# A change to a kernel

A Trainium2 kernel in Tile. Each change is traced through the code before it is run; then its result is given, and at the end why.

## The inputs

From the reference program:

~~~python
kernel_name = 'mk_conv_preact_d2_conv_nchw512_ad2af8'
~~~

The reference program's inputs, by name, type and shape:

~~~text
x: float32 [8, 512, 32, 32]
L0_conv_cv1_w: float32 [512, 512, 1, 1]
L0_conv_cv1_bn: float32 [4, 512]
L0_conv_cv2_w: float32 [512, 1024, 1, 1]
L0_conv_cv2_bn: float32 [4, 512]
L0_conv_m_cv1_w: float32 [2, 256, 256, 3, 3]
L0_conv_m_cv1_bn: float32 [2, 4, 256]
L0_conv_m_qkv_w: float32 [2, 768, 256, 1, 1]
L0_conv_m_rw: float32 [2, 1, 4, 64, 1, 32]
L0_conv_m_rh: float32 [2, 1, 4, 64, 32, 1]
L0_conv_m_cv2_w: float32 [2, 256, 256, 1, 1]
L0_conv_m_cv2_bn: float32 [2, 4, 256]
L1_conv_dw_w: float32 [512, 1, 3, 3]
L1_conv_dw_b: float32 [512]
L1_conv_bn1_g: float32 [512]
L1_conv_bn1_b: float32 [512]
L1_conv_bn1_m: float32 [512]
L1_conv_bn1_v: float32 [512]
L1_conv_pw_w: float32 [512, 512, 1, 1]
L1_conv_pw_b: float32 [512]
L1_conv_bn2_g: float32 [512]
L1_conv_bn2_b: float32 [512]
L1_conv_bn2_m: float32 [512]
L1_conv_bn2_v: float32 [512]
~~~

## The kernel

This version passes the check below. Parts that the changes do not touch are left out, as marked.

~~~python
from contextlib import ExitStack
import concourse.bass as bass
import concourse.tile as tile
from concourse import mybir
from concourse._compat import with_exitstack
from concourse.masks import make_identity
F32 = mybir.dt.float32
AF = mybir.ActivationFunctionType
ALU = mybir.AluOpType
AX = mybir.AxisListType
P = 128
B, C, F = 8, 512, 32
HW = F * F
KC = C // P
C2 = 256
HEADS, HD = 4, 64
GROUP = 16
NBN = 24
BN0, BN1, BN2, BN3, BN4, BN5 = 0, 4, 8, 12, 16, 20
V_BN, V_AB, V_DW, V_RW, V_RH = 0, 96, 104, 140, 268
V_N = 396
LIMIT = 1e20
PITCH = F // 4 + 1
NWORK = 11
NRING = 4
class InOrder:
    def __init__(self, tc, engine):
        self.tc, self.engine, self.last = tc, engine, None
    def __getattr__(self, name):
        method = getattr(self.engine, name)
        def call(*args, **kwargs):
            made = method(*args, **kwargs)
            if self.last is not None:
                how = mybir.DependencyInfo(
                    mybir.DependencyClass.NoSync, mybir.DependencyReason.DATA
                )
                self.tc.add_manual_dep(made.ins, self.last, how, reason="in_order")
            self.last = made.ins.name
            return made
        return call
class Engines:
    def __init__(self, tc):
        nc = tc.nc
        self.tensor, self.vector = InOrder(tc, nc.tensor), InOrder(tc, nc.vector)
        self.scalar, self.sync = InOrder(tc, nc.scalar), InOrder(tc, nc.sync)
        self.gpsimd = nc.gpsimd
@with_exitstack
def fast_kernel(
# ... lines 49 to 61 left out
):
    nc = Engines(tc)
    const = ctx.enter_context(tc.tile_pool(name="const", bufs=1))
    workp = ctx.enter_context(tc.tile_pool(name="work", bufs=NWORK))
    ringp = ctx.enter_context(tc.tile_pool(name="ring", bufs=NRING))
    dram = ctx.enter_context(tc.tile_pool(name="dram", bufs=1, space=bass.MemoryType.DRAM))
    small = ctx.enter_context(tc.tile_pool(name="small", bufs=4))
    ps_big = ctx.enter_context(tc.tile_pool(name="ps_big", bufs=2, space=bass.MemoryType.PSUM))
    ps_acc = ctx.enter_context(tc.tile_pool(name="ps_acc", bufs=3, space=bass.MemoryType.PSUM))
    ps_mm = ctx.enter_context(tc.tile_pool(name="ps_mm", bufs=1, space=bass.MemoryType.PSUM))
    def const_tile(shape, name):
        return const.tile(shape, F32, tag=name, name=name)
    def work_tile(name):
        return workp.tile([P, HW], F32, tag="work", name=name)
    def big_tile(name):
        return ps_big.tile([P, 2, 512], F32, tag="big", name=name)
    def bank_tile(name):
        return ps_acc.tile([P, 512], F32, tag="acc", name=name)
    pt = [const_tile([P, HW], f"pt{c}") for c in range(KC)]
    x_all = const_tile([P, KC, HW], "xt")
    xt = [x_all[:, c, :] for c in range(KC)]
    h_all = const_tile([P, KC, HW], "ht")
    ht = [h_all[:, c, :] for c in range(KC)]
    def load_chunk(dst, b, c):
        nc.sync.dma_start(dst[c], x[b, c * P : (c + 1) * P, :])
    def load(dst, b):
        for c in range(KC):
            load_chunk(dst, b, c)
# ... lines 90 to 93 left out
    nc.scalar.dma_start(g_sb, gmat)
    w1_sb = const_tile([P, KC, C], "w1_sb")
    nc.scalar.dma_start(w1_sb, w1)
    wm2_sb = const_tile([P, 2, 2, C2], "wm2_sb")
    wpw_sb = const_tile([P, KC, C], "wpw_sb")
    y0 = const_tile([P, 2, HW], "y0")
    yp = [const_tile([P, 4, 2, F, PITCH], f"yp{l}") for l in range(2)]
    z = const_tile([P, 2, HW], "z")
    qy = const_tile([P, 2, HW], "qy")
    kr = const_tile([P, 2, HW], "kr")
    vt = const_tile([P, HW // P, C2], "vt")
    u_dram = [
        [dram.tile([P, 2, 4, 2, P], F32, tag=f"u{l}_{i}", name=f"u{l}") for i in range(6)]
        for l in range(2)
    ]
    raw = [[t.rearrange("p a b -> p (a b)")[:, : 6 * C2] for t in (qy, kr, vt)]]
    spare = h_all.rearrange("p a b -> p (a b)")
    raw.append([spare[:, i * 6 * C2 : (i + 1) * 6 * C2] for i in range(2)])
    raw[1].append(x_all.rearrange("p a b -> p (a b)")[:, : 6 * C2])
    def load_raw(l, dy):
        nc.sync.dma_start(raw[l][dy], wm1[:, l, 3 * dy : 3 * dy + 3])
    for dy in range(3):
        load_raw(0, dy)
    ones = const_tile([P, 32], "ones")
    nc.gpsimd.memset(ones, 1.0)
    rng = const_tile([P, B * 2 * HEADS], "rng")
    rng_used = [0]
    mhalf = const_tile([P, NBN], "mhalf")
    nc.gpsimd.memset(mhalf, -0.5)
    for t in yp:
        nc.gpsimd.memset(t, 0.0)
    bn = v_sb[:, V_BN : V_BN + 4 * NBN].rearrange("p (f n) -> p f n", n=NBN)
    sc = const_tile([P, NBN], "sc")
    bi = const_tile([P, NBN], "bi")
    nc.vector.tensor_scalar(sc[:, :BN4], bn[:, 3, :BN4], 1e-3, None, ALU.add)
    nc.vector.tensor_scalar(sc[:, BN4:], bn[:, 3, BN4:], 1e-5, None, ALU.add)
    nc.gpsimd.tensor_tensor(sc, sc, mhalf, ALU.pow)
    nc.vector.tensor_tensor(sc, sc, bn[:, 0, :], ALU.mult)
    nc.vector.tensor_tensor(bi, bn[:, 2, :], sc, ALU.mult)
    nc.vector.tensor_tensor(bi, bn[:, 1, :], bi, ALU.subtract)
    ab = const_tile([P, 8], "ab")
    nc.vector.tensor_tensor(ab, v_sb[:, V_AB : V_AB + 8], sc[:, BN4:], ALU.mult)
    nc.vector.tensor_tensor(bi[:, BN4:], bi[:, BN4:], ab, ALU.add)
    sc12 = const_tile([P, 4], "sc12")
    nc.vector.tensor_scalar(sc12, sc[:, BN2 : BN2 + 4], -1.0 / 12.0, None, ALU.mult)
    dw = v_sb[:, V_DW : V_DW + 9 * KC].rearrange("p (c t) -> p c t", t=9)
    rw = v_sb[:, V_RW : V_RW + 4 * F].rearrange("p (l m w) -> p l m w", l=2, w=F)
    rh = v_sb[:, V_RH : V_RH + 4 * F].rearrange("p (l m h) -> p l m h", l=2, h=F)
    def act(o, i, func, n):
        nc.scalar.activation(o, i, func, bias=bi[:, n : n + 1], scale=sc[:, n : n + 1])
    def img(ap):
        return ap.rearrange("p (h w) -> p h w", w=F)
    def flat(ps):
        return ps.rearrange("p n f -> p (n f)")
    def by_phase(ap):
        return ap.rearrange("p (h t r) -> p r h t", t=F // 4, r=4)
    def phases(ap):
        return ap.rearrange("p (r h t) -> p r h t", h=F, t=F // 4)
    def rows(ap):
        return ap.rearrange("p (q t) -> p q t", t=F // 4)
    def inner(t, m):
        return t[:, :, m, :, : F // 4]
    def kc2(ap):
        return ap.rearrange("p (m c) -> p m c", m=2)
    def pump(bg, n=1):
        for _ in range(min(n, len(bg))):
            piece = bg.pop(0)
            if piece is None:
                return
            piece()
    def flush(bg):
        while bg:
            pump(bg, len(bg))
    PAIRS = ((1, 2), (3, 4), (0, 5))
    def transform_weights(l):
        tt, stt = nc.vector.tensor_tensor, nc.vector.scalar_tensor_tensor
        planes = {}
        def halves(t):
            return kc2(t[:, : 2 * C2]), kc2(t[:, 2 * C2 :])
        def along_rows(j, dy):
            g = [kc2(raw[l][dy][:, 2 * C2 * t : 2 * C2 * (t + 1)]) for t in range(3)]
            t = planes[j, dy] = work_tile("uplane")
            p, q = halves(t)
            if j == 2:
                nc.scalar.mul(p, g[0], 1.5)
                nc.scalar.mul(q, g[2], 6.0)
                return
            a, _ = halves(work_tile("wtmp"))
            if j == 0:
                tt(a, g[0], g[2], ALU.add)
                tt(p, a, g[1], ALU.add)
                tt(q, a, g[1], ALU.subtract)
            else:
                stt(a, g[2], 4.0, g[0], ALU.mult, ALU.add)
                stt(p, g[1], 2.0, a, ALU.mult, ALU.add)
                stt(q, g[1], -2.0, a, ALU.mult, ALU.add)
        def store(j, c, t):
            for m in range(2):
                src = t.rearrange("p (i m x) -> p i m x", i=2, m=2)[:, :, m]
                dst = u_dram[l][2 * j + m][:, :, c].rearrange("p i k o -> p i (k o)")
                nc.sync.dma_start(dst, src)
        def inner_rows(j):
            t = work_tile("ucomp")
            tt(t, planes[j, 0], planes[j, 2], ALU.add)
            u = work_tile("ucomp")
            tt(u, t, planes[j, 1], ALU.add)
            store(j, 1, u)
            tt(t, t, planes[j, 1], ALU.subtract)
            store(j, 2, t)
        def outer_rows(j):
            for c, dy in ((0, 0), (3, 2)):
                t = planes.pop((j, dy))
                nc.scalar.mul(t, t, 2.0)
                store(j, c, t)
        work = []
        for j in range(3):
            work += [lambda j=j, dy=dy: along_rows(j, dy) for dy in range(3)]
            work += [lambda j=j: inner_rows(j), lambda j=j: outer_rows(j)]
        return work
    def ring_sources():
        for b in range(B):
            for l in range(2):
                for i in range(6):
                    yield u_dram[l][i].rearrange("p a b c d -> p (a b c d)"), 2048
                yield wqkv[:, l].rearrange("p k o -> p (k o)"), 1536
            for m in range(KC):
                yield w2[:, :, m * P : (m + 1) * P], 1024
# ... lines 221 to 223 left out
    def ring_load(n=1):
        for _ in range(n):
            if len(sources) <= held[0]:
                held[1] += bool(held[0])
                continue
            src = sources.pop(0)
            t = ringp.tile([P, 2048], F32, tag="ring", name="wring")
            o = t[:, : src[1]]
            if src[1] == 1024:
                o = o.rearrange("p (k o) -> p k o", o=P)
            nc.sync.dma_start(o, src[0])
            ring.append(t)
    class Weights:
        def __enter__(self):
            return ring.pop(0)
        def __exit__(self, *_):
            ring_load()
    def group_norm(src, dst, chunks):
        n = len(chunks)
        mv = small.tile([P, n, 2], F32, tag=f"mv{n}", name="mv", bufs=2)
        gm, rs, nb = (
            small.tile([P, n], F32, tag=f"{t}{n}", name=t, bufs=2) for t in ("gm", "rs", "nb")
        )
        def stats(i, c):
            st = small.tile([P, 2, 6], F32, tag="st", name="st")
            for h in range(2):
                nc.vector.bn_stats(st[:, h, :], src[c][:, h * 512 : (h + 1) * 512])
            nc.vector.bn_aggr(mv[:, i, :], st)
        d = small.tile([P, n], F32, tag=f"d{n}", name="d", bufs=2)
        def means():
            pm = ps_mm.tile([P, 512], F32, tag="mm", name="pm")
            nc.tensor.matmul(pm[:, :n], g_sb, mv[:, :, 0], start=True, stop=True)
            nc.vector.tensor_copy(gm, pm[:, :n])
            nc.vector.tensor_tensor(d, mv[:, :, 0], gm, ALU.subtract)
            nc.vector.tensor_tensor(d, d, d, ALU.mult)
            nc.vector.tensor_tensor(d, d, mv[:, :, 1], ALU.add)
        def deviations():
            pv = ps_mm.tile([P, 512], F32, tag="mm", name="pv")
            nc.tensor.matmul(pv[:, :n], g_sb, d, start=True, stop=True)
            nc.vector.tensor_scalar(rs, pv[:, :n], 1e-5, None, ALU.add)
            nc.gpsimd.tensor_tensor(rs, rs, mhalf[:, :n], ALU.pow)
            nc.vector.scalar_tensor_tensor(nb, gm, -1.0, rs, ALU.mult, ALU.mult)
        def apply(i, c):
            nc.scalar.activation(
                dst(c), src[c], AF.Identity, bias=nb[:, i : i + 1], scale=rs[:, i : i + 1]
            )
        work = [lambda i=i, c=c: stats(i, c) for i, c in enumerate(chunks)]
        work += [means, deviations]
        work += [lambda i=i, c=c: apply(i, c) for i, c in enumerate(chunks)]
        return work
    def layer1_front():
        norm = {}
        def normed(c):
            norm[c] = work_tile("xn")
            return norm[c]
        gn = [group_norm(xt, normed, chunks) for chunks in ((0, 1), (2, 3))]
        def before(c):
            gn[c // 2][4 + c % 2]()
            nc.scalar.mul(ht[c], norm[c], dw[:, c, 4:5])
        def tap(c, t):
            dst, src = img(ht[c]), img(norm[c])
            dy, dx = t // 3 - 1, t % 3 - 1
            o = dst[:, max(0, -dy) : F - max(0, dy), max(0, -dx) : F - max(0, dx)]
            i = src[:, max(0, dy) : F - max(0, -dy), max(0, dx) : F - max(0, -dx)]
            nc.vector.scalar_tensor_tensor(o, i, dw[:, c, t : t + 1], o, ALU.mult, ALU.add)
        def relu(c):
            norm.pop(c)
            act(ht[c], ht[c], AF.Relu, BN4 + c)
        def prune(c):
            keep = small.tile([P, 1], F32, tag="keep", name="keep")
            nc.vector.tensor_reduce(keep, ht[c], AX.X, ALU.max)
            nc.vector.tensor_scalar(keep, keep, 4.0, None, ALU.is_ge)
            nc.gpsimd.tensor_scalar(ht[c], ht[c], keep, 1.0, ALU.mult, ALU.mult)
        taps = []
        for c in range(KC):
            taps += [lambda c=c, t=t: tap(c, t) for t in range(9) if t != 4]
            taps[-1] = lambda c=c, last=taps[-1]: (last(), relu(c))
            if c:
                taps.insert(9 * c, lambda c=c: prune(c - 1))
        taps.append(lambda: prune(KC - 1))
        return gn[0][:4], gn[1][:4], [lambda c=c: before(c) for c in range(KC)], taps
    def layer1_back(b):
        box = {}
        def half(m, n):
            ps = bank_tile("ps_pw")
            for k in range(KC):
                nc.tensor.matmul(
                    ps,
                    wpw_sb[:, k, m * P : (m + 1) * P],
                    ht[k][:, n * 512 : (n + 1) * 512],
                    start=(k == 0),
                    stop=(k == KC - 1),
                )
            if n == 0:
                box[m] = work_tile("pw")
            act(box[m][:, n * 512 : (n + 1) * 512], ps, AF.Relu, BN5 + m)
        def finish(m):
            w = box.pop(m)
            keep = small.tile([P, 1], F32, tag="keep2", name="keep2")
            nc.vector.tensor_reduce(keep, w, AX.X, ALU.max)
            nc.vector.tensor_scalar(keep, keep, 1e-3, None, ALU.is_ge)
            nc.vector.scalar_tensor_tensor(xt[m], w, keep, xt[m], ALU.mult, ALU.add)
            nc.sync.dma_start(out[b, m * P : (m + 1) * P, :], xt[m])
        halves = [lambda m=m, n=n: half(m, n) for m in range(KC) for n in range(2)]
        return halves, [lambda m=m: finish(m) for m in range(KC)]
    def cv1():
        open_ = {}
        def first(m, ks):
            if m not in open_:
                open_[m] = big_tile("ps_cv1")
            ps = open_[m]
            for k in ks:
                for n in range(2):
                    nc.tensor.matmul(
                        ps[:, n, :],
                        w1_sb[:, k, m * P : (m + 1) * P],
                        pt[k][:, n * 512 : (n + 1) * 512],
                        start=(k == 0),
                        stop=(k == KC - 1),
                    )
            if ks[-1] == KC - 1:
                act(inner(yp[0], m - 2), by_phase(flat(ps)), AF.Silu, BN0 + m)
        def half(m, n):
            ps = bank_tile("ps_y0")
            for k in range(KC):
                nc.tensor.matmul(
                    ps,
                    w1_sb[:, k, m * P : (m + 1) * P],
                    pt[k][:, n * 512 : (n + 1) * 512],
                    start=(k == 0),
                    stop=(k == KC - 1),
                )
            dst = phases(y0[:, m, :])[:, :, n * 16 : n * 16 + 16]
            act(dst, by_phase(ps), AF.Silu, BN0 + m)
        return (
            [lambda m=m, ks=ks: first(m, ks) for m in (2, 3) for ks in ((0, 1), (2, 3))],
            [lambda m=m, n=n: half(m, n) for m in range(2) for n in range(2)],
        )
    def conv3(l, fill, early, ends_work):
# ... lines 363 to 365 left out
        def tap(r, off):
            n = 2 * F * PITCH
            a = yf[:, r * n + off : (r + 1) * n + off]
            return a.rearrange("p (q t) -> p q t", t=PITCH)[:, :, :n8]
        d = [tap(3, -1), tap(0, 0), tap(1, 0), tap(2, 0), tap(3, 0), tap(0, 1)]
        keep = {}
        def temps():
            t = work_tile("vtmp")
            return rows(t[:, :512]), rows(t[:, 512:])
        comps = [t.rearrange("p a b -> p (a b)") for t in (kr, vt, qy)]
        def component(j, c):
            return comps[j][:, c * 512 : (c + 1) * 512]
        def along_rows(j):
# ... lines 379 to 392 left out
            else:
                c, e = keep.pop("ce")
                g, h = temps()
                tt(g, d[0], d[2], ALU.subtract)
# ... lines 397 to 400 left out
        def across_rows(j, pair):
            x = pair.rearrange("p (q i y t) -> p q i y t", q=4, y=2, t=n8)
            o = [component(j, c).rearrange("p (q i t) -> p q i t", q=4, t=n8) for c in range(4)]
            tt(o[1], x[:, :, :, 0], x[:, :, :, 1], ALU.add)
            tt(o[2], x[:, :, :, 1], x[:, :, :, 0], ALU.subtract)
            last = F // 2 - 1
            tt(o[0][:, :, 1:], x[:, :, :last, 1], x[:, :, 1:, 1], ALU.subtract)
            nc.scalar.mul(o[0][:, :, 0], x[:, :, 0, 1], -1.0)
            tt(o[3][:, :, :last], x[:, :, :last, 0], x[:, :, 1:, 0], ALU.subtract)
            nc.scalar.copy(o[3][:, :, last], x[:, :, last, 0])
        def products(j):
            ps = big_tile("ps_c3")
            place = {1: 0, 0: 1, 2: 2, 3: 3}
            with Weights() as wt:
                u = wt.rearrange("p (i c k o) -> p i c k o", i=2, c=4, k=2)
                for c in (1, 2, 0, 3):
                    for i in range(2):
                        at = place[c] * 256 + i * P
                        for k in range(2):
                            nc.tensor.matmul(
                                flat(ps)[:, at : at + P],
                                u[:, i, c, k, :],
                                component(j, c)[:, (2 * i + k) * P : (2 * i + k + 1) * P],
                                start=(k == 0),
                                stop=(k == 1),
                            )
            return [rows(flat(ps)[:, place[c] * 256 : (place[c] + 1) * 256]) for c in range(4)]
        def rows_back(ms, dst):
            c1 = rows(work_tile("c1")[:, :256])
            nc.scalar.copy(c1, ms[1])
            o = dst.rearrange("p (q y t) -> p q y t", y=2, t=n8)
            even, odd = o[:, :, 0], o[:, :, 1]
            tt(even, ms[2], c1, ALU.add)
            tt(odd, c1, ms[2], ALU.subtract)
            tt(even, ms[0], even, ALU.add)
            tt(odd, odd, ms[3], ALU.subtract)
        inner_planes = [work_tile("mid") for _ in range(2)]
        outer_planes = [work_tile("mid") for _ in range(2)]
        ys = []
        def along_back(m):
            ab = inner_planes[m].rearrange("p (j i n) -> p j i n", j=2, i=2)
            sd, y = work_tile("sd"), work_tile("y")
            tt(sd[:, :512].rearrange("p (j n) -> p j n", j=2), ab[:, :, 0], ab[:, :, 1], ALU.add)
            tt(
                sd[:, 512:].rearrange("p (j n) -> p j n", j=2),
                ab[:, :, 0],
                ab[:, :, 1],
                ALU.subtract,
            )
            su, uu, dd, vv = (sd[:, i * 256 : (i + 1) * 256] for i in range(4))
            y4 = y.rearrange("p (r n) -> p r n", r=4)
            stt(y4[:, 0], uu, -0.25, su, ALU.mult, ALU.add)
            stt(y4[:, 3], vv, -2.0, dd, ALU.mult, ALU.add)
            stt(y4[:, 1], vv, -0.5, dd, ALU.mult, ALU.add)
            tt(y4[:, 2], su, uu, ALU.subtract)
            ys.append(y)
        def close(m, ms):
            pc = outer_planes[m][:, :512]
            rows_back(ms, pc)
            ends = ys[m].rearrange("p (r n) -> p r n", r=4)[:, 0:4:3]
            tt(ends, ends, pc.rearrange("p (r n) -> p r n", r=2), ALU.subtract)
            n = 2 * l + m
            nc.scalar.activation(
                z[:, m, :],
                ys[m],
                AF.Silu,
                bias=bi[:, BN2 + n : BN2 + n + 1],
                scale=sc12[:, n : n + 1],
            )
        across_rows(0, along_rows(0))
        pump(fill, early)
        across_rows(1, along_rows(1))
        pair = along_rows(2)
        rows_back(products(0), inner_planes[0][:, :512])
        across_rows(2, pair)
        rows_back(products(0), inner_planes[1][:, :512])
        rows_back(products(1), inner_planes[0][:, 512:])
        along_back(0)
        rows_back(products(1), inner_planes[1][:, 512:])
        pump(ends_work)
        along_back(1)
        ms = products(2)
        pump(ends_work)
        close(0, ms)
        ms = products(2)
        flush(fill)
        close(1, ms)
        flush(ends_work)
    def qkv(l, bg, counts):
        counts = list(counts)
        with Weights() as wt:
            w = wt[:, : 6 * C2].rearrange("p (k o) -> p k o", k=2)
            def products(ms):
                tiles = [big_tile("ps_qk") for _ in ms]
                for k in range(2):
                    for m, ps in zip(ms, tiles):
                        for n in range(2):
                            nc.tensor.matmul(
                                ps[:, n, :],
                                w[:, k, m * P : (m + 1) * P],
                                z[:, k, n * 512 : (n + 1) * 512],
                                start=(k == 0),
                                stop=(k == 1),
                            )
                return tiles
            pump(bg, counts.pop(0))
            for m, ps in enumerate(products((2, 3))):
                kk = phases(kr[:, m, :])
                full = [P, 4, F, F // 4]
                col = rw[:, l, m, :].rearrange("p (t r) -> p r t", r=4)
                row = rh[:, l, m, :].unsqueeze(1).unsqueeze(3)
                nc.vector.tensor_tensor(
                    kk, phases(flat(ps)), col.unsqueeze(2).to_broadcast(full), ALU.add
                )
                nc.gpsimd.tensor_tensor(kk, kk, row.to_broadcast(full), ALU.add)
                pump(bg, counts.pop(0))
            for g in range(2):
                ps = ps_big.tile([P, 4, C2], F32, tag="big", name="ps_v")
                for j in range(4):
                    jt = 4 * g + j
                    for k in range(2):
                        nc.tensor.matmul(
                            ps[:, j, :],
                            z[:, k, jt * P : (jt + 1) * P],
                            w[:, k, 2 * C2 : 3 * C2],
                            start=(k == 0),
                            stop=(k == 1),
                        )
                nc.scalar.copy(vt[:, 4 * g : 4 * g + 4, :], ps)
                pump(bg, counts.pop(0))
            for m in range(2):
                (ps,) = products((m,))
                nc.scalar.copy(qy[:, m, :], flat(ps))
                pump(bg, counts.pop(0))
    def attention(bg, when, tail):
        last = HW // P - 1
        steps = [(m, ih, jt) for m in range(2) for ih in range(2) for jt in range(HW // P)]
        es, sm, accs, rs = {}, {}, {}, {}
        quarters = [(r, c) for c in range(2) for r in range(2)]
        def half(r):
            return slice(r * HD, (r + 1) * HD)
        def scores(s):
            m, ih, jt = steps[s]
            ps = big_tile("ps_s")
            for a, c in quarters:
                j = jt * P + c * HD
                nc.tensor.matmul(
                    ps[half(c), a, :],
                    kr[half(a), m, j : j + HD],
                    qy[half(a), m, ih * 512 : (ih + 1) * 512],
                    start=True,
                    stop=True,
                )
            e = work_tile("e").rearrange("p (a n) -> p a n", a=2)
            nc.scalar.activation(flat(e), flat(ps), AF.Exp, scale=HD ** -0.5)
            es[s] = e
            if jt == 1:
                sm[m, ih] = work_tile("sum").rearrange("p (a n) -> p a n", a=2)
                nc.vector.tensor_tensor(flat(sm[m, ih]), flat(es[s - 1]), flat(e), ALU.add)
            elif jt:
                t = flat(sm[m, ih])
                nc.vector.tensor_tensor(t, t, flat(e), ALU.add)
        def values(s):
            m, ih, jt = steps[s]
            if jt == 0:
                accs[m, ih] = [bank_tile(f"ps_av{r}") for r in range(2)]
            e = es.pop(s)
            for r, a in quarters:
                h = 2 * m + a
                nc.tensor.matmul(
                    accs[m, ih][r][half(a), :],
                    vt[half(r), jt, h * HD : (h + 1) * HD],
                    e[half(r), a, :],
                    start=(jt == 0),
                    stop=(jt == last),
                )
            if jt == last:
                lo, hi = accs.pop((m, ih))
                part = work_tile("part")[:, :512]
                nc.scalar.copy(part, hi)
                zz = z[:, m, ih * 512 : (ih + 1) * 512]
                nc.vector.tensor_tensor(zz, lo, part, ALU.add)
        def sums(m):
            dn = ps_mm.tile([P, 512], F32, tag="mm", name="ps_dn")
            for i in range(4):
                t = sm[m, i // 2]
                nc.tensor.matmul(
                    dn[32 * i : 32 * (i + 1), :], ones, t[:, i % 2, :], start=True, stop=True
                )
            n = rng_used[0]
            rng_used[0] += 2
            r = work_tile("r")
            nc.scalar.activation(r[:, 512:], dn, AF.Copy, accum_out=rng[:, n : n + 1])
            def part(q):
                c = slice(q * 128, (q + 1) * 128)
                nc.vector.reciprocal(r[:, c], dn[:, c])
            def spread():
                wide = rs[m] = work_tile("rw")
                for i in range(4):
                    for h in range(2):
                        at = (i % 2) * HD + 32 * h
                        nc.scalar.dma_start(
                            wide[at : at + 32, (i // 2) * 512 : (i // 2 + 1) * 512],
                            r[32 * i : 32 * (i + 1), :512],
                        )
            def check():
                nc.scalar.activation(
                    r[:, 512:], r[:, :512], AF.Copy, accum_out=rng[:, n + 1 : n + 2]
                )
            return [lambda q=q: part(q) for q in range(4)], spread, check
        def scale(m):
            nc.vector.tensor_tensor(z[:, m, :], z[:, m, :], rs.pop(m), ALU.mult)
        for s in range(len(steps) + 2):
            if s < len(steps):
                scores(s)
            if s >= 2:
                values(s - 2)
            if s == 19:
                parts, spread, check = sums(0)
            if 20 <= s < 24:
                parts[s - 20]()
            if s == 25:
                spread()
                check()
            if s == 29:
                scale(0)
            if s in when:
                pump(bg)
        flush(bg)
        tail[0]()
        parts, spread, check = sums(1)
        for part in parts:
            part()
        spread()
        tail[1]()
        scale(1)
        check()
    def cv2m(l):
        for n in range(2):
            for m in range(2):
                ps = bank_tile("ps_m2")
                for k in range(2):
                    nc.tensor.matmul(
                        ps,
                        wm2_sb[:, l, k, m * P : (m + 1) * P],
                        z[:, k, n * 512 : (n + 1) * 512],
                        start=(k == 0),
                        stop=(k == 1),
                    )
                t = work_tile("m2")[:, :512]
                act(t, ps, AF.Silu, BN3 + 2 * l + m)
                r = slice(2 * n, 2 * n + 2)
                dst = inner(yp[1], m) if l == 0 else phases(qy[:, m, :])
                nc.vector.tensor_tensor(dst[:, r], phases(t), inner(yp[l], m)[:, r], ALU.add)
    def cv2():
        open_ = {}
        def rhs(k, n):
            i, m = k // 2, k % 2
            if i in (1, 2):
                return yp[i - 1][:, 2 * n : 2 * n + 2, m, :, : F // 4]
            return (y0 if i == 0 else qy)[:, m, n * 512 : (n + 1) * 512]
        def products(m, ks):
            if m not in open_:
                open_[m] = big_tile("ps_cv2"), ring.pop(0)
            ps, wt = open_[m]
            w = wt[:, : 2 * KC * P].rearrange("p (k o) -> p k o", o=P)
            for k in ks:
                for n in range(2):
                    nc.tensor.matmul(
                        ps[:, n, :],
                        w[:, k, :],
                        rhs(k, n),
                        start=(k == 0),
                        stop=(k == 2 * KC - 1),
                    )
        def finish(m):
            ps, _ = open_.pop(m)
            ring_load()
            t = work_tile("c2")
            act(by_phase(t), phases(flat(ps)), AF.Silu, BN1 + m)
            nc.vector.tensor_tensor(xt[m], t, xt[m], ALU.add)
        return products, finish
    gn = group_norm(pt, lambda c: pt[c], range(KC))
    flush(gn)
    flush(transform_weights(0))
    ring_load(NRING)
    nc.sync.dma_start(wm2_sb, wm2)
    nc.sync.dma_start(wpw_sb, wpw)
    QUIET = (5, 8, 11, 14, 17, 18, 24, 26, 27, 28, 30, 31, 32, 33)
    halves, finishes, taps, before, late = [], [], [], [], []
    for b in range(B):
        first, y0_work = cv1()
        pump(first)
        pump(taps, 2)
        pump(late)
        pump(first)
        pump(taps, 2)
        pump(late)
        pump(before)
        pump(first)
        pump(taps, 2)
        pump(before)
        pump(first)
        pump(taps, 3)
        pump(y0_work, 2)
        conv3(0, y0_work, 1, [])
        if b == 0:
            for dy in range(3):
                load_raw(1, dy)
            taps = transform_weights(1)
        elif b + 1 < B:
            load(pt, b + 1)
        qkv(0, taps, (4, 2, 2, 2, 2, 2, 2))
        attention(taps, QUIET, (lambda: pump(halves), lambda: pump(halves, 2)))
        pump(finishes)
        if b == 0:
            held[0] = 0
            ring_load(held[1])
            load(pt, b + 1)
        cv2m(0)
        pump(halves, 2)
        conv3(1, halves, 1, finishes)
        load(xt, b)
        stats = group_norm(pt, lambda c: pt[c], range(KC)) if b + 1 < B else []
        qkv(1, [], (0,) * 7)
        products, finish = cv2()
        attention(
            stats[:KC],
            (6, 10, 14, 17),
            (lambda: products(0, (0, 1)), lambda: (products(0, (2, 3, 4, 5)), products(1, (0,)))),
        )
        stats = stats[KC:]
        cv2m(1)
        early, late, before, taps = layer1_front()
        products(1, (1, 2, 3))
        pump(stats)
        products(1, (4, 5))
        pump(stats)
        products(0, (6, 7))
        finish(0)
        pump(early)
        products(1, (6, 7))
        finish(1)
        pump(early)
        pump(stats, 2)
        products(2, (0, 1, 2))
        pump(early)
        pump(stats, 2)
        products(2, (3, 4))
        pump(early)
        products(2, (5, 6, 7))
        pump(before)
        finish(2)
        pump(taps, 3)
        pump(late)
        products(3, (0, 1, 2, 3))
        pump(taps, 3)
        pump(before)
        products(3, (4, 5, 6, 7))
        pump(taps, 4)
        finish(3)
        pump(late)
        halves, finishes = layer1_back(b)
    flush(late)
    flush(before)
    flush(taps)
    while halves:
        pump(halves, 2)
        pump(finishes)
    nc.vector.tensor_scalar(rng, rng, LIMIT, None, ALU.is_lt)
    oks = small.tile([P, 1], F32, tag="oks", name="oks", bufs=1)
    nc.vector.tensor_reduce(oks, rng, AX.X, ALU.min)
    pk = ps_mm.tile([P, 512], F32, tag="mm", name="pk")
    nc.tensor.matmul(pk[:1, :1], oks, ones[:, :1], start=True, stop=True)
    nc.vector.tensor_scalar(flag, pk[:1, :1], P - 0.5, None, ALU.is_lt)
@with_exitstack
def general_kernel(
    ctx: ExitStack,
    tc: tile.TileContext,
    x: bass.AP,
    vecs: bass.AP,
    gmat: bass.AP,
    w1: bass.AP,
    wm1: bass.AP,
    wqkv: bass.AP,
    wm2: bass.AP,
    w2: bass.AP,
    wpw: bass.AP,
    out: bass.AP,
):
    nc = tc.nc
    const = ctx.enter_context(tc.tile_pool(name="g_const", bufs=1))
    epool = ctx.enter_context(tc.tile_pool(name="g_epool", bufs=2))
    accp = ctx.enter_context(tc.tile_pool(name="g_accp", bufs=1))
    small = ctx.enter_context(tc.tile_pool(name="g_small", bufs=4))
    ps_big = ctx.enter_context(tc.tile_pool(name="gps_big", bufs=2, space=bass.MemoryType.PSUM))
    ps_t = ctx.enter_context(tc.tile_pool(name="gps_t", bufs=2, space=bass.MemoryType.PSUM))
    ps_mm = ctx.enter_context(tc.tile_pool(name="gps_mm", bufs=2, space=bass.MemoryType.PSUM))
    def const_tile(shape, name):
        return const.tile(shape, F32, tag=name, name=name)
    pt = [const_tile([P, HW], f"pt{c}") for c in range(KC)]
    xt = [const_tile([P, HW], f"xt{c}") for c in range(KC)]
    def load(dst, b):
        for c in range(KC):
            nc.sync.dma_start(dst[c], x[bass.ds(b, 1), c * P : (c + 1) * P, :].rearrange("o c n -> (o c) n"))
    v_sb = const_tile([P, V_N], "v_sb")
    nc.scalar.dma_start(v_sb, vecs)
# ... lines 808 to 817 left out
    nc.scalar.dma_start(wqkv_sb, wqkv)
    nc.sync.dma_start(wm2_sb, wm2)
    nc.sync.dma_start(wm1_sb[:, 1], wm1[:, 1])
    nc.sync.dma_start(w2_sb, w2)
    nc.sync.dma_start(wpw_sb, wpw)
    ident = const_tile([P, P], "ident")
    make_identity(nc, ident)
    mhalf = const_tile([P, NBN], "mhalf")
    nc.gpsimd.memset(mhalf, -0.5)
    y0 = const_tile([P, 2, HW], "y0")
    yp = [const_tile([P, 2, F + 2, F + 2], f"yp{l}") for l in range(2)]
    for t in yp:
        nc.gpsimd.memset(t, 0.0)
    z = const_tile([P, 2, HW], "z")
    qy = const_tile([P, 2, HW], "qy")
    kr = const_tile([P, 2, HW], "kr")
    vt = const_tile([P, HW // P, C2], "vt")
    at = [const_tile([P, 4, 512], f"at{i}") for i in range(2)]
    bn = v_sb[:, V_BN : V_BN + 4 * NBN].rearrange("p (f n) -> p f n", n=NBN)
    sc = const_tile([P, NBN], "sc")
    bi = const_tile([P, NBN], "bi")
    nc.vector.tensor_scalar(sc[:, :BN4], bn[:, 3, :BN4], 1e-3, None, ALU.add)
    nc.vector.tensor_scalar(sc[:, BN4:], bn[:, 3, BN4:], 1e-5, None, ALU.add)
    nc.gpsimd.tensor_tensor(sc, sc, mhalf, ALU.pow)
    nc.vector.tensor_tensor(sc, sc, bn[:, 0, :], ALU.mult)
    nc.vector.tensor_tensor(bi, bn[:, 2, :], sc, ALU.mult)
# ... lines 844 to 849 left out
    rh = v_sb[:, V_RH : V_RH + 4 * F].rearrange("p (l m h) -> p l m h", l=2, h=F)
    def act(o, i, func, n):
        nc.scalar.activation(o, i, func, bias=bi[:, n : n + 1], scale=sc[:, n : n + 1])
    def img(ap):
        return ap.rearrange("p (h w) -> p h w", w=F)
    def flat(ps):
        return ps.rearrange("p n f -> p (n f)")
    def inner(t, m):
        return t[:, m, 1 : F + 1, 1 : F + 1]
    def group_norm(src, dst):
        mv = small.tile([P, KC, 2], F32, tag="mv", name="mv", bufs=2)
        gm = small.tile([P, KC], F32, tag="gm", name="gm", bufs=2)
        rs = small.tile([P, KC], F32, tag="rs", name="rs", bufs=2)
        def stats(c):
            st = small.tile([P, 2, 6], F32, tag="st", name="st")
            for n in range(2):
                nc.vector.bn_stats(st[:, n, :], src[c][:, n * 512 : (n + 1) * 512])
            nc.vector.bn_aggr(mv[:, c, :], st)
        def groups():
            pm = ps_mm.tile([P, 512], F32, tag="mm", name="pm")
            nc.tensor.matmul(pm[:, :KC], g_sb, mv[:, :, 0], start=True, stop=True)
            nc.vector.tensor_copy(gm, pm[:, :KC])
            d = small.tile([P, KC], F32, tag="d", name="d", bufs=2)
            nc.vector.tensor_tensor(d, mv[:, :, 0], gm, ALU.subtract)
            nc.vector.tensor_tensor(d, d, d, ALU.mult)
            nc.vector.tensor_tensor(d, d, mv[:, :, 1], ALU.add)
            pv = ps_mm.tile([P, 512], F32, tag="mm", name="pv")
            nc.tensor.matmul(pv[:, :KC], g_sb, d, start=True, stop=True)
            nc.vector.tensor_scalar(rs, pv[:, :KC], 1e-5, None, ALU.add)
            nc.gpsimd.tensor_tensor(rs, rs, mhalf[:, :KC], ALU.pow)
        def apply(c):
            nc.vector.tensor_scalar(
                dst[c], src[c], gm[:, c : c + 1], rs[:, c : c + 1], ALU.subtract, ALU.mult
            )
        work = [lambda c=c: stats(c) for c in range(KC)]
        work.append(groups)
        work += [lambda c=c: apply(c) for c in range(KC)]
        return work
    def layer1_front():
        work = group_norm(xt, pt)
        for c in range(KC):
            src = img(pt[c])
            acc = accp.tile([P, HW], F32, tag="acc", name="acc")
            dst = img(acc)
            def tap(t, c=c, src=src, dst=dst):
                dy, dx = t // 3 - 1, t % 3 - 1
                o = dst[:, max(0, -dy) : F - max(0, dy), max(0, -dx) : F - max(0, dx)]
                i = src[:, max(0, dy) : F - max(0, -dy), max(0, dx) : F - max(0, -dx)]
                nc.vector.scalar_tensor_tensor(o, i, dw[:, c, t : t + 1], o, ALU.mult, ALU.add)
            def first(c=c, acc=acc):
                nc.vector.tensor_scalar(acc, pt[c], dw[:, c, 4:5], None, ALU.mult)
            def last(c=c, acc=acc):
                act(pt[c], acc, AF.Relu, BN4 + c)
                keep = small.tile([P, 1], F32, tag="keep", name="keep")
                nc.vector.tensor_reduce(keep, pt[c], AX.X, ALU.max)
                nc.vector.tensor_scalar(keep, keep, 4.0, None, ALU.is_ge)
                nc.gpsimd.tensor_scalar(pt[c], pt[c], keep, 1.0, ALU.mult, ALU.mult)
            work.append(first)
            work += [lambda t=t, tap=tap: tap(t) for t in range(9) if t != 4]
            work.append(last)
        return work
    def layer1_back(b):
        for m in range(KC):
            ps = ps_big.tile([P, 2, 512], F32, tag="big", name="gps_pw")
            for k in range(KC):
                for n in range(2):
                    nc.tensor.matmul(
                        ps[:, n, :],
                        wpw_sb[:, k, m * P : (m + 1) * P],
                        pt[k][:, n * 512 : (n + 1) * 512],
                        start=(k == 0),
                        stop=(k == KC - 1),
                    )
            act(flat(ps), flat(ps), AF.Relu, BN5 + m)
            keep = small.tile([P, 1], F32, tag="keep2", name="keep2")
            nc.vector.tensor_reduce(keep, flat(ps), AX.X, ALU.max)
            nc.vector.tensor_scalar(keep, keep, 1e-3, None, ALU.is_ge)
            nc.vector.scalar_tensor_tensor(xt[m], flat(ps), keep, xt[m], ALU.mult, ALU.add)
            nc.sync.dma_start(out[bass.ds(b, 1), m * P : (m + 1) * P, :].rearrange("o c n -> (o c) n"), xt[m])
    def cv1():
        for m in (2, 3, 0, 1):
            ps = ps_big.tile([P, 2, 512], F32, tag="big", name="gps_cv1")
            for k in range(KC):
                for n in range(2):
                    nc.tensor.matmul(
                        ps[:, n, :],
                        w1_sb[:, k, m * P : (m + 1) * P],
                        pt[k][:, n * 512 : (n + 1) * 512],
                        start=(k == 0),
                        stop=(k == KC - 1),
                    )
            if m < 2:
                act(y0[:, m, :], flat(ps), AF.Silu, BN0 + m)
            else:
                act(inner(yp[0], m - 2), img(flat(ps)), AF.Silu, BN0 + m)
    def conv3(l):
        src = yp[l]
        for m in range(2):
            ps = ps_big.tile([P, 2, 512], F32, tag="big", name="gps_c3")
            for i in range(18):
                t, k = i // 2, i % 2
                dy, dx = t // 3, t % 3
                for n in range(2):
                    nc.tensor.matmul(
                        ps[:, n, :],
                        wm1_sb[:, l, t, m, k, :],
                        src[:, k, dy + 16 * n : dy + 16 * n + 16, dx : dx + F],
                        start=(i == 0),
                        stop=(i == 17),
                    )
            act(z[:, m, :], flat(ps), AF.Silu, BN2 + 2 * l + m)
    def qkv(l):
        for m in range(4):
            ps = ps_big.tile([P, 2, 512], F32, tag="big", name="gps_qk")
            for k in range(2):
                for n in range(2):
                    nc.tensor.matmul(
                        ps[:, n, :],
                        wqkv_sb[:, l, k, m * P : (m + 1) * P],
                        z[:, k, n * 512 : (n + 1) * 512],
                        start=(k == 0),
                        stop=(k == 1),
                    )
            if m < 2:
                nc.scalar.activation(qy[:, m, :], flat(ps), AF.Copy, scale=HD ** -0.5)
            else:
                kk = img(kr[:, m - 2, :])
                nc.vector.tensor_tensor(
                    kk,
                    img(flat(ps)),
                    rw[:, l, m - 2, :].unsqueeze(1).to_broadcast([P, F, F]),
                    ALU.add,
                )
                nc.gpsimd.tensor_tensor(
                    kk, kk, rh[:, l, m - 2, :].unsqueeze(2).to_broadcast([P, F, F]), ALU.add
                )
        for g in range(2):
            ps = ps_big.tile([P, 4, C2], F32, tag="big", name="gps_v")
            for j in range(4):
                jt = 4 * g + j
                for k in range(2):
                    nc.tensor.matmul(
                        ps[:, j, :],
                        z[:, k, jt * P : (jt + 1) * P],
                        wqkv_sb[:, l, k, 2 * C2 : 3 * C2],
                        start=(k == 0),
                        stop=(k == 1),
                    )
            nc.scalar.copy(vt[:, 4 * g : 4 * g + 4, :], ps)
    def attention(work):
# ... lines 1000 to 1003 left out
        def scores(s):
            h, ib, it = steps[s]
            r0, m, i0 = (h % 2) * HD, h // 2, ib * 512 + it * P
            ps = ps_big.tile([P, 2, 512], F32, tag="big", name="gps_s")
            for n in range(2):
                nc.tensor.matmul(
                    ps[:, n, :],
                    qy[r0 : r0 + HD, m, i0 : i0 + P],
                    kr[r0 : r0 + HD, m, n * 512 : (n + 1) * 512],
                    start=True,
                    stop=True,
                )
            nmax = small.tile([P, 1], F32, tag="nmax", name="nmax")
            nc.vector.tensor_reduce(nmax, flat(ps), AX.X, ALU.max, negate=True)
            e = epool.tile([P, HW], F32, tag="e", name="e")
            den = small.tile([P, 1], F32, tag="den", name="den")
            nc.scalar.activation(e, flat(ps), AF.Exp, bias=nmax, accum_out=den)
            nc.vector.reciprocal(den, den)
            nc.gpsimd.tensor_scalar(e, e, den, 1.0, ALU.mult, ALU.mult)
            probs[s] = e
        def transposes(s):
            it = steps[s][2]
            e = probs.pop(s)
            for half in range(2):
                pt_ = ps_t.tile([P, 4, P], F32, tag="t", name="gps_tr")
                for j in range(4):
                    jt = 4 * half + j
                    nc.tensor.transpose(pt_[:, j, :], e[:, jt * P : (jt + 1) * P], ident)
                dst = at[half][:, :, it * P : (it + 1) * P]
                if half == 0:
                    nc.vector.tensor_copy(dst, pt_)
                else:
                    nc.scalar.copy(dst, pt_)
        def values(s):
            h, ib, _ = steps[s]
            r0, m = (h % 2) * HD, h // 2
            pv = ps_mm.tile([P, 512], F32, tag="mm", name="gps_av")
            for jt in range(8):
                nc.tensor.matmul(
                    pv[r0 : r0 + HD, :],
                    vt[:, jt, h * HD : (h + 1) * HD],
                    at[jt // 4][:, jt % 4, :],
# ... lines 1046 to 1060 left out
    def cv2m(l):
        for m in range(2):
            ps = ps_big.tile([P, 2, 512], F32, tag="big", name="gps_m2")
            for k in range(2):
                for n in range(2):
                    nc.tensor.matmul(
                        ps[:, n, :],
                        wm2_sb[:, l, k, m * P : (m + 1) * P],
                        z[:, k, n * 512 : (n + 1) * 512],
                        start=(k == 0),
                        stop=(k == 1),
                    )
            act(flat(ps), flat(ps), AF.Silu, BN3 + 2 * l + m)
            dst = inner(yp[1], m) if l == 0 else img(qy[:, m, :])
            nc.vector.tensor_tensor(dst, img(flat(ps)), inner(yp[l], m), ALU.add)
    def cv2():
        def rhs(k, n):
            i, m = k // 2, k % 2
            if i in (1, 2):
                return yp[i - 1][:, m, 1 + 16 * n : 17 + 16 * n, 1 : F + 1]
            return (y0 if i == 0 else qy)[:, m, n * 512 : (n + 1) * 512]
        for m in range(KC):
            ps = ps_big.tile([P, 2, 512], F32, tag="big", name="gps_cv2")
            for k in range(2 * KC):
                for n in range(2):
                    nc.tensor.matmul(
                        ps[:, n, :],
                        w2_sb[:, k, m * P : (m + 1) * P],
                        rhs(k, n),
                        start=(k == 0),
                        stop=(k == 2 * KC - 1),
                    )
            act(flat(ps), flat(ps), AF.Silu, BN1 + m)
            nc.vector.tensor_tensor(xt[m], flat(ps), xt[m], ALU.add)
# ... lines 1095 to 1109 left out
def conv_stack_kernel(tc, *args):
    nc = tc.nc
    with tc.tile_pool(name="flagp", bufs=1) as flagp:
        flag = flagp.tile([1, 1], mybir.dt.int32, tag="flag", name="flag")
        fast_kernel(tc, flag, *args)
        again = nc.values_load(flag[0:1, 0:1], min_val=0, max_val=1)
        with tc.If(again > 0):
            general_kernel(tc, *args)
def kernel(**inputs):
# ... lines 1119 to 1124 left out
    def chunks(v):
        v = v.reshape(v.shape[:-1] + (-1, P))
        return np.moveaxis(v, -1, 0)
    def by_input(w):
        w = np.swapaxes(w, -1, -2)
        w = w.reshape(w.shape[:-2] + (-1, P, w.shape[-1]))
        return np.ascontiguousarray(np.moveaxis(w, -2, 0))
    def cols(v):
        return v.reshape(P, -1)
# ... lines 1134 to 1164 left out
    for name, v in arrays.items():
        maps[f"in_{name}"] = v
        args.append(nc.dram_tensor(f"in_{name}", v.shape, F32, kind="ExternalInput").ap())
    args.append(nc.dram_tensor("out_0", (B, C, HW), F32, kind="ExternalOutput").ap())
# ... lines 1169 to 1173 left out
~~~

## The check

Each version is built for the chip and then run in the instruction-level simulator with its race detector on. The run must end, and the outputs must be finite and agree with the reference within bounds. A version can fail by a data race, a semaphore race, a deadlock, NaN or inf, wrong values, a read of memory that it has not written, or a refusal by the build. The simulator fills memory that was never written with NaN and refuses most reads of bytes that still belong to an earlier tile. Tile gives a tile its slot at its first write; tiles of one tag take their slots in the order in which the code first writes them, while other ready work may be reordered; a deadlock over slots is found when the kernel is built.

## Change 1, to the kernel above

~~~diff
--- before.py
+++ after.py
@@ -118,6 +118,8 @@
     nc.gpsimd.memset(ones, 1.0)
     rng = const_tile([P, B * 2 * HEADS], "rng")
     rng_used = [0]
+    warm = const_tile([P, 1], "warm")
+    nc.gpsimd.memset(warm, 0.0)
     mhalf = const_tile([P, NBN], "mhalf")
     nc.gpsimd.memset(mhalf, -0.5)
     for t in yp:
@@ -479,12 +481,10 @@
         rows_back(products(1), inner_planes[1][:, 512:])
         pump(ends_work)
         along_back(1)
-        ms = products(2)
-        pump(ends_work)
-        close(0, ms)
-        ms = products(2)
+        close(0, products(2))
+        close(1, products(2))
+        nc.scalar.activation(warm, warm, AF.Exp)
         flush(fill)
-        close(1, ms)
         flush(ends_work)
     def qkv(l, bg, counts):
         counts = list(counts)
@@ -597,19 +597,18 @@
             def spread():
                 wide = rs[m] = work_tile("rw")
                 for i in range(4):
-                    for h in range(2):
-                        at = (i % 2) * HD + 32 * h
-                        nc.scalar.dma_start(
-                            wide[at : at + 32, (i // 2) * 512 : (i // 2 + 1) * 512],
-                            r[32 * i : 32 * (i + 1), :512],
-                        )
+                    row = r[32 * i : 32 * i + 1, :512].unsqueeze(1).to_broadcast([1, HD, 512])
+                    nc.sync.dma_start(
+                        wide[half(i % 2), (i // 2) * 512 : (i // 2 + 1) * 512], row
+                    )
             def check():
                 nc.scalar.activation(
                     r[:, 512:], r[:, :512], AF.Copy, accum_out=rng[:, n + 1 : n + 2]
                 )
             return [lambda q=q: part(q) for q in range(4)], spread, check
-        def scale(m):
-            nc.vector.tensor_tensor(z[:, m, :], z[:, m, :], rs.pop(m), ALU.mult)
+        def scale(m, ih):
+            c = slice(ih * 512, (ih + 1) * 512)
+            nc.vector.tensor_tensor(z[:, m, c], z[:, m, c], rs[m][:, c], ALU.mult)
         for s in range(len(steps) + 2):
             if s < len(steps):
                 scores(s)
@@ -622,18 +621,18 @@
             if s == 25:
                 spread()
                 check()
-            if s == 29:
-                scale(0)
+            if s in (29, 30):
+                scale(0, s - 29)
             if s in when:
                 pump(bg)
         flush(bg)
-        tail[0]()
         parts, spread, check = sums(1)
         for part in parts:
             part()
         spread()
-        tail[1]()
-        scale(1)
+        tail()
+        scale(1, 0)
+        scale(1, 1)
         check()
     def cv2m(l):
         for n in range(2):
@@ -677,8 +676,10 @@
             ps, _ = open_.pop(m)
             ring_load()
             t = work_tile("c2")
-            act(by_phase(t), phases(flat(ps)), AF.Silu, BN1 + m)
-            nc.vector.tensor_tensor(xt[m], t, xt[m], ALU.add)
+            act(t, flat(ps), AF.Silu, BN1 + m)
+            o = xt[m].rearrange("p (h t r) -> p h t r", t=F // 4, r=4)
+            i = t.rearrange("p (r h t) -> p h t r", h=F, t=F // 4)
+            nc.vector.tensor_tensor(o, i, o, ALU.add)
         return products, finish
     gn = group_norm(pt, lambda c: pt[c], range(KC))
     flush(gn)
@@ -692,16 +693,16 @@
         first, y0_work = cv1()
         pump(first)
         pump(taps, 2)
-        pump(late)
         pump(first)
         pump(taps, 2)
+        pump(first)
+        pump(late)
+        pump(taps, 2)
+        pump(first)
         pump(late)
         pump(before)
-        pump(first)
         pump(taps, 2)
         pump(before)
-        pump(first)
-        pump(taps, 3)
         pump(y0_work, 2)
         conv3(0, y0_work, 1, [])
         if b == 0:
@@ -710,29 +711,25 @@
             taps = transform_weights(1)
         elif b + 1 < B:
             load(pt, b + 1)
-        qkv(0, taps, (4, 2, 2, 2, 2, 2, 2))
-        attention(taps, QUIET, (lambda: pump(halves), lambda: pump(halves, 2)))
+        qkv(0, taps, (4, 0, 3, 2, 2, 2, 0))
+        attention(taps, QUIET, lambda: pump(halves, 3))
         pump(finishes)
         if b == 0:
             held[0] = 0
             ring_load(held[1])
             load(pt, b + 1)
         cv2m(0)
-        pump(halves, 2)
+        pump(halves)
         conv3(1, halves, 1, finishes)
         load(xt, b)
         stats = group_norm(pt, lambda c: pt[c], range(KC)) if b + 1 < B else []
         qkv(1, [], (0,) * 7)
         products, finish = cv2()
-        attention(
-            stats[:KC],
-            (6, 10, 14, 17),
-            (lambda: products(0, (0, 1)), lambda: (products(0, (2, 3, 4, 5)), products(1, (0,)))),
-        )
+        attention(stats[:KC], (6, 10, 14, 17), lambda: products(0, range(6)))
         stats = stats[KC:]
         cv2m(1)
         early, late, before, taps = layer1_front()
-        products(1, (1, 2, 3))
+        products(1, (0, 1, 2, 3))
         pump(stats)
         products(1, (4, 5))
         pump(stats)
@@ -744,22 +741,23 @@
         pump(early)
         pump(stats, 2)
         products(2, (0, 1, 2))
-        pump(early)
         pump(stats, 2)
         products(2, (3, 4))
         pump(early)
         products(2, (5, 6, 7))
+        pump(early)
+        finish(2)
+        pump(late)
         pump(before)
-        finish(2)
         pump(taps, 3)
-        pump(late)
         products(3, (0, 1, 2, 3))
         pump(taps, 3)
         pump(before)
         products(3, (4, 5, 6, 7))
-        pump(taps, 4)
+        pump(taps)
         finish(3)
         pump(late)
+        pump(taps, 2)
         halves, finishes = layer1_back(b)
     flush(late)
     flush(before)
~~~

### Trace

1. The hunks in order.
   - Setup: adds const tile `warm` [P, 1] and a GpSimd memset to 0.0.
   - `conv3` end: the two `products(2)` calls go directly into `close`, one `pump(ends_work)` is removed, and `nc.scalar.activation(warm, warm, AF.Exp)` is added before `flush(fill)`.
   - `spread`: eight scalar-queue DMAs of 32 rows become four sync-queue DMAs, each broadcasting one row of `r` to 64 rows of `wide`.
   - `scale(m)` becomes `scale(m, ih)`, at s = 29 and 30, with `rs[m]` no longer popped.
   - Attention tail: one callable, run after `spread()`.
   - `cv2.finish`: Silu writes `t` contiguously, and the add into `xt[m]` does the permutation.
   - Main loop: the pump order and counts of `first`, `late`, `before`, `taps`, `halves`, `early` and the cv2 products change.

2. `warm`: who writes it before the first read? `nc.gpsimd.memset(warm, 0.0)` covers all 128 × 1 elements, and Tile orders the activation after it. Input and output are the same [P, 1] AP in SBUF, which ScalarE may read and write. The initial access is sound. The later values need tracing, in step 9.

3. `conv3` end: do the weights still match? `ring_sources` yields i = 0..5 as 2j+m. The calls run `products(0)` twice, `products(1)` twice, `products(2)` twice, so m = 0 and then 1 within j = 2. `close(0, products(2))` gets i = 4 and `close(1, products(2))` gets i = 5. The `big` tag has two slots, and the second call can reuse slots released by earlier readers. The order is unchanged.

4. `spread` values: is row 32i enough? `dn[32 * i : 32 * (i + 1), :]` is `ones` [P, 32] transposed times `t`, so its 32 rows are equal and row 32i stands for all of them. For i = 0..3 the targets are `half(0)` columns 0–511, `half(1)` columns 0–511, `half(0)` columns 512–1023, and `half(1)` columns 512–1023. All 128 × 1024 of `wide` is written. The name `half` resolves to the slice helper inside `attention`. The source is [1, 64, 512] and the destination [64, 512], 32768 elements each. Rank need not agree: `load_raw` copies `wm1[:, l, 3 * dy : 3 * dy + 3]`, a source of higher rank, into a [P, 1536] slice. The Trainium skill's DMA page says a source may repeat as a broadcast, and here only the source does. The destination partition is dim 0.

5. Could the sync queue now block `spread`? Sync entries ahead of it are ring loads, `load(pt, ...)`, `load_raw`, weight stores and `load(xt, b)`. Each waits only on work issued earlier in the code, and at b = 0 the remaining stores come at s = 5 and 8, before s = 25. No entry ahead waits on `scale`, so no cycle forms. In `scale(m, ih)`, column half `ih` of `wide` multiplies the same half of `z`. At m = 0, `z` is complete at s = 17 and the scales run at 29 and 30. Keeping `rs[m]` in the dict does not hold a slot, since releases follow accessors, as with `sm`, which is never popped.

6. `finish`: do the indices agree? Before, t[(h t r)] took ps[(r h t)]. Now `o` is xt viewed as [P, 32, 8, 4] over h, t, r, and `i` reads t[(r h t)] in that same order, so h = 1, t = 2, r = 3 reads 3·256 + 8 + 2 = 778 and updates 32 + 8 + 3 = 43, as before. Three free dims are already used by the `kk` add with unmergeable broadcasts. The input and output views of `xt[m]` coincide.

7. Pump counts. `taps` has 36 entries: c1's first tap is index 8, `prune(0)` is 9, c2's first tap is 17 and c3's is 26.
   - The loop tail pumps 3 + 3 + 1 + 2 = 9, indices 0–8; `before(1)` is issued ahead of index 8.
   - The next iteration pumps 2 four times, indices 9–16, while `before(2)` and `before(3)` are issued before index 17.
   - `qkv` takes seven counts summing to 13, which leaves 6 for `QUIET` plus a flush.
   - `early` is pumped four times before `before(0)`. `late` runs stats 2 after `finish(2)`, stats 3 after `finish(3)`, then means and deviations ahead of `before(2)`.
   - Halves: 3 in the tail (m0 both, m1 n0), `finish(0)`, one more (m1 n1), one early (m2 n0), `finish(1)`, then the flush does m2 n1 and m3, followed by `finish(2)` and `finish(3)`. Each finish has both halves.
   - `products(0, range(6))` uses y0 and both `yp`, not `qy`. `products(1, (0, 1, 2, 3))` starts its own group at k = 0 and pops the next ring tile.

8. Work slots: 11, taken from the free pool. Rotation is excluded because `sm[0, 0]` lives from s = 1 to 19 across more than 11 `e` tiles. At b = 0 the 13 pieces in `qkv` end with three planes of j = 2 live. At s = 5 there are three planes, one sum, three `e` and two `ucomp`: 9. For later b, `xn` of chunk 3 lives until s = 17, beside two sums, three `e` and a `part`: 7. In the `conv3(1)` lines that are printed, the `pw` tiles held are no more at the start than before, and at the end about eight tiles are live. `along_rows` is partly left out; its entry load from outside did not grow. No slot cycle appears.

9. Does `warm` keep a harmless value? The activation computes func(scale * in + bias), and here input and output are the same tile. Nothing resets it: the memset stands in setup, outside `for b in range(B)`. `conv3` is called twice per batch, 16 times in all. The values are:
   - b = 0: call 1 gives exp(0) = 1; call 2 gives 2.71828.
   - b = 1: call 3 gives exp(2.718) ≈ 15.154; call 4 gives exp(15.154) ≈ 3.81e6.
   - b = 2: call 5 asks for exp(3.81e6). The fp32 maximum is near 3.4e38, or exp(88.7), so the result is +Inf.
   - Calls 6 to 16 read +Inf and write +Inf.

   The ScalarE page of the Trainium skill gives exp(+Inf) no finite result, and says that exp overflows far positive.

10. Does the infinity reach an output? No line reads `warm` besides the activation itself. `rng`, `flag`, `z` and `out` are computed from other tiles, so the stored results stay finite. The overflow is on the way: an instruction's fp32 output is non-finite from the third batch on, regardless of input data or schedule, since a read-after-write chain on one tile fixes the sequence.

11. Weighing. Broadcast spread, permuted add, pump order and slot counts all close. The one fault met on every schedule is the unreset in-place Exp, which becomes +Inf at the fifth `conv3`, provided the simulator's finiteness test covers intermediate tiles as well as `out`. If only outputs are tested, the value is dead and the version would pass. The forecast is an infinity on the way, at `nc.scalar.activation(warm, warm, AF.Exp)` in b = 2.

Verdict before the run: it produces NaN or inf (chance of passing: 22 in 100).

### Result

The version produced NaN or inf.

~~~text
NonfiniteError: dt.float32@warm_125_set:[[1, 128], [1, 1]]_acted has 128 nonfinite elements, 100%
~~~

## Trying a fix

Step 9 found this fault: the in-place Exp on `warm` reaches +Inf at the fifth `conv3`. The message names `warm`, written by an activation, with 128 nonfinite elements, 100%, which is the whole [P, 1] tile. The repair needs a fixed finite input, and `ones[:, :1]` supplies one.

~~~diff
--- before.py
+++ after.py
@@ -484,5 +484,5 @@
         close(0, products(2))
         close(1, products(2))
-        nc.scalar.activation(warm, warm, AF.Exp)
+        nc.scalar.activation(warm, ones[:, :1], AF.Exp)
         flush(fill)
         flush(ends_work)
~~~

`ones` is set once to 1.0 and never rewritten, so each of the 16 activations writes about 2.718 and nothing feeds back. The Exp stays at the same place in `conv3`, with no new tile or slot. The remaining risk is a second fault in later batches or in the final comparison, behind the stop at `warm`; the traced broadcast, permutation and pump counts make that unlikely. Chance of passing: 87 in 100.

The patched version passed the check.

The run confirms that `warm` stays finite and that no second fault lay behind the stop; the patched version was not run on a chip. The patch cures the fault and gives up nothing of the change. The setup memset of `warm` is now redundant. "The repair needs a fixed finite input" is too narrow: a memset of `warm` before each Exp would cure it too. The shown code has no other in-place Exp.

## Why change 1 failed

The deciding rule comes from the message: the simulator tests an activation's result even when nothing uses it. No printed line reads `warm` apart from the Exp. Before the change no such tile existed, and the printed Exp in `attention` writes a work tile from PSUM, so no value was carried from call to call. The ScalarE page of the Trainium skill says that exp overflows far positive and that an input of +Inf gives +Inf. No printed output depends on `warm`, so on a chip (not run) the infinity would be expected to stay in a dead tile; here it is the checker that objects.

The trace in hindsight. The forecast was right, and by the real cause. Step 9 decided it, and the patched version's pass bears it out. The result settles step 11's doubt whether the finiteness test "covers intermediate tiles": it does.

Step 8 is false in "beside two sums, three `e` and a `part`: 7". At s = 17 `scores` has step 17, (m, ih, jt) = (1, 0, 1), which creates `sm[1, 0]`; `sm[0, 0]` and `sm[0, 1]` live until s = 19. Three sums give 1 + 3 + 3 + 1 = 8, still under 11.

Step 8's "about eight" concerns the end of `conv3`, whose lines are printed; the load earlier, inside `along_rows`, cannot be counted because lines of it are left out.

Step 5's list of sync entries is incomplete: it omits the output stores in `finish`, `nc.sync.dma_start(out[b, m * P : (m + 1) * P, :], xt[m])`. It also omits the setup loads of `wm2_sb` and `wpw_sb` and the earlier `spread` copies, which are now on this queue. All of these too wait only on work issued earlier, so its conclusion stands.

To carry over. When a change adds a dummy activation that reads and writes one tile inside a repeated function, iterate its value over every call from its single initialisation: this simulator rejects an activation's non-finite result even in a tile nothing else reads.
